# A change to a kernel

A Trainium2 kernel in Tile. Each change is traced through the code before it is run; then its result is given, and at the end why.

## The inputs

From the reference program:

~~~python
kernel_name = 'mk_flamingo_gated_d4_seqx_r8_2cd954'
~~~

The reference program's inputs, by name, type and shape:

~~~text
x: float32 [32, 64, 256]
ctx_2048: float32 [32, 64, 256]
mask_BxS2_bk0: bool [32, 64]
g_xattn: float32 [4]
g_ffn: float32 [4]
L0_ffn_gate_w: float32 [8, 256]
L0_ffn_w1: float32 [8, 256, 176]
L0_ffn_w3: float32 [8, 256, 176]
L0_ffn_w2: float32 [8, 176, 256]
L0_ffn_sw1: float32 [256, 352]
L0_ffn_sw3: float32 [256, 352]
L0_ffn_sw2: float32 [352, 256]
L1_xattn_Wq: float32 [256, 256]
L1_xattn_Wg: float32 [256, 256]
L1_xattn_bg: float32 [256]
L1_xattn_Wkv: float32 [512, 256]
L1_xattn_Wo: float32 [256, 256]
L1_ffn_router_w: float32 [8, 256]
L1_ffn_gate_w: float32 [8, 512, 256]
L1_ffn_up_w: float32 [8, 512, 256]
L1_ffn_down_w: float32 [8, 256, 512]
L2_xattn_Wq: float32 [256, 256]
L2_xattn_Wk: float32 [64, 256]
L2_xattn_Wv: float32 [64, 256]
L2_xattn_Wfc: float32 [256, 256]
L2_xattn_bfc: float32 [256]
L2_ffn_W1: float32 [7, 256, 256]
L2_ffn_Wg: float32 [7, 256, 256]
L2_ffn_W2: float32 [7, 256, 256]
L2_ffn_Ws1: float32 [256, 256]
L2_ffn_Wsg: float32 [256, 256]
L2_ffn_Ws2: float32 [256, 256]
L2_ffn_gate_w: float32 [256, 7]
L2_ffn_gate_b: float32 [7]
L2_ffn_biases: float32 [7]
L3_xattn_decay: float32 []
L3_xattn_W_in: float32 [256, 256]
L3_xattn_b_in: float32 [256]
L3_xattn_W_out: float32 [256, 256]
L3_xattn_b_out: float32 [256]
L3_xattn_gamma: float32 [256]
L3_xattn_beta: float32 [256]
L3_ffn_w1: float32 [1024, 256]
L3_ffn_w2: float32 [256, 1024]
~~~

## The kernel

This version passes the check below. Parts that the changes do not touch are left out, as marked.

~~~python
import math
from contextlib import ExitStack, contextmanager
import concourse.bass as bass
import concourse.tile as tile
from concourse import mybir
from concourse.masks import make_identity
F32 = mybir.dt.float32
F32R = mybir.dt.float32r
F16 = mybir.dt.float16
BF16 = mybir.dt.bfloat16
I32 = mybir.dt.int32
I8 = mybir.dt.int8
# ... lines 13 to 15 left out
AX = mybir.AxisListType
PSUM = bass.MemoryType.PSUM
DRAM = bass.MemoryType.DRAM
P = 128
D = 256
NT = 16
TOK = NT * P
G = 4
GT = NT // G
BIG = 1.0e30
LN_EPS = 1e-5
class K:
    def __init__(self, tc, ctx, a, out, upto=8, only=None):
# ... lines 29 to 31 left out
        self.const = e(tc.tile_pool(name="const", bufs=1))
        self.wk = e(tc.tile_pool(name="wk", bufs=2))
        self.sm = e(tc.tile_pool(name="sm", bufs=4))
        self.ps = e(tc.tile_pool(name="ps", bufs=2, space=PSUM))
        self.dr = e(tc.tile_pool(name="dr", bufs=1, space=DRAM))
    def pool(self, name, bufs=2, side=None):
        return self.tc.tile_pool(name=name, bufs=bufs, reuse_waits="tile", **({"side": side} if side else {}))
# ... lines 39 to 68 left out
    def load_split(self, pool, name, src, parts, cols, eng_hi="act", eng_lo="dve", step=512, dma=None):
# ... lines 70 to 72 left out
        for c0 in range(0, cols, step):
            n = min(step, cols - c0)
            st = self.wk.tile([P, step], F32, name="wstage", tag="wstage", bufs=2)
# ... lines 76 to 78 left out
    def setup(self):
        nc, a, const = self.nc, self.a, self.const
        self.X = const.tile([P, NT, D], F32, name="X")
# ... lines 82 to 91 left out
        self.tg = const.tile([P, 8], F32, name="tg")
# ... lines 93 to 150 left out
    def ln_group(self, g, dst, eng="pool"):
        nc = self.nc
        st = self.sm.tile([P, GT, 6], F32, name="st", tag="st")
# ... lines 154 to 170 left out
        return self.wk.tile([P, GT, D], F32, name="xn", tag="xn", bufs=2)
    def transpose_group(self, pl, xn, split=True, bufs=2):
# ... lines 173 to 187 left out
    def l0x(self):
        nc, a, tc = self.nc, self.a, self.tc
        with self.pool("l0x") as pl:
# ... lines 191 to 207 left out
            nc.vector.tensor_scalar(valg, val, self.tg[:, 0:1], None, ALU.mult)
            for g in range(G):
                xn = self.xn_tile()
                self.ln_group(g, xn)
                th, tl = self.transpose_group(pl, xn)
# ... lines 213 to 222 left out
                for i in range(GT):
                    t = g * GT + i
                    c = slice(i * P, (i + 1) * P)
# ... lines 226 to 230 left out
                    nc.vector.tensor_reduce(mx, s, AX.X, ALU.max)
# ... lines 232 to 235 left out
                    nc.scalar.activation(pr, s, AF.Exp, bias=nm, scale=1.0 / 16.0, accum_out=sm)
# ... lines 237 to 247 left out
                    nc.vector.scalar_tensor_tensor(self.X[:, t, :], o, rsg, self.X[:, t, :], ALU.mult, ALU.add)
    def route(self, keep, sel, E, KK, NB, all_be=False):
        with self.pool("rt", 2, "right") as pl:
            return self.route_in(keep, pl, sel, E, KK, NB, all_be)
    def route_in(self, keep, pl, sel, E, KK, NB, all_be):
        nc, V = self.nc, self.nc.vector
# ... lines 254 to 258 left out
        def bc(x):
            return x.unsqueeze(1).to_broadcast([P, E, NT])
        rev = self.revidx[:, 0:E, :]
        oh = []
        cur = sel
        for k in range(KK):
            m = keep.tile([P, NT], F32, name=f"m{k}", bufs=1)
            V.tensor_reduce(m, over_e(cur), AX.X, ALU.max)
            eq = t3("eq")
            V.tensor_tensor(eq, cur, bc(m), ALU.is_equal)
# ... lines 269 to 271 left out
            V.tensor_reduce(m2, over_e(pr), AX.X, ALU.max)
            o = keep.tile([P, E, NT], F32, name=f"oh{k}", bufs=1)
            V.tensor_tensor(o, pr, bc(m2), ALU.is_equal)
            oh.append((o, m))
            if k < KK - 1:
# ... lines 277 to 279 left out
        ohs = t3("ohs", BF16)
        if KK == 2:
            V.tensor_tensor(ohs, oh[0][0], oh[1][0], ALU.add)
        else:
            o2 = t3("ohs2")
            V.tensor_tensor(o2, oh[0][0], oh[1][0], ALU.add)
            V.tensor_tensor(ohs, o2, oh[2][0], ALU.add)
        rp = self.p_f([P, 2, P])
        flat = ohs.rearrange("p e t -> p (e t)")
# ... lines 289 to 301 left out
        W = (NB + 7) // 8
        R = P if all_be else 1
        eb1 = eb[0:R, 0 : E - 1].unsqueeze(1).to_broadcast([R, W * 8, E - 1])
        ib = self.iota[0:R, 0 : W * 8].unsqueeze(2).to_broadcast([R, W * 8, E - 1])
        ge = pl.tile([R, W * 8, E - 1], F32, name="ge", bufs=1)
        V.tensor_tensor(ge, ib, eb1, ALU.is_ge)
        be = keep.tile([R, W * 8], F32, name="be", bufs=1)
        V.tensor_reduce(be, ge, AX.X, ALU.add)
        bs = pl.tile([1, W, 8], F32, name="bs", bufs=1)
        V.tensor_tensor(
            bs, be[0:1].rearrange("o (w i) -> o w i", i=8), self.pow8.unsqueeze(1).to_broadcast([1, W, 8]), ALU.mult
        )
        wd = pl.tile([1, W], F32, name="wd", bufs=1)
        V.tensor_reduce(wd, bs, AX.X, ALU.add)
        words = keep.tile([1, W], I32, name="words", bufs=1)
        V.tensor_copy(words, wd)
        s1 = t3("s1")
        V.tensor_tensor(fl(s1), fl(inc), rp[:, 1, 0:N], ALU.subtract)
        s2 = t3("s2")
        V.tensor_tensor(fl(s2), fl(s1), rp[:, 0, 0:N], ALU.add)
        s3 = t3("s3")
        bb = base.unsqueeze(2).to_broadcast([P, E, NT])
        V.scalar_tensor_tensor(s3, bb, 128.0, s2, ALU.mult, ALU.add)
        slot = pl.tile([P, KK, NT], F32, name="slot", bufs=1)
        for k in range(KK):
            q = t3(f"q{k}")
            V.tensor_tensor(q, oh[k][0], s3, ALU.mult)
            V.tensor_reduce(slot[:, k, :], over_e(q), AX.X, ALU.add)
        hii = pl.tile([P, KK, NT], I32, name="hii", bufs=1)
        V.tensor_scalar(hii, slot, 1.0 / 128.0, -0.498, ALU.mult, ALU.add)
        hif = pl.tile([P, KK, NT], F32, name="hif", bufs=1)
        V.tensor_copy(hif, hii)
        lof = pl.tile([P, KK, NT], F32, name="lof", bufs=1)
        V.scalar_tensor_tensor(lof, hif, -128.0, slot, ALU.mult, ALU.add)
        pm = self.p_f([P, 2, NB])
        for k in range(KK):
            B = pl.tile([P, NT, 2, NB], F16, name="permB", bufs=2)
            e = B[:, :, 1, :]
            V.tensor_tensor(
                e, self.iota[:, 0:NB].unsqueeze(1).to_broadcast([P, NT, NB]), hif[:, k, :].unsqueeze(2).to_broadcast([P, NT, NB]), ALU.is_equal
            )
            nc.gpsimd.tensor_tensor(B[:, :, 0, :], e, self.tokid1.unsqueeze(2).to_broadcast([P, NT, NB]), ALU.mult)
            if k != 1:
                nc.gpsimd.tensor_scalar(e, e, float(k), 0.0, ALU.mult, ALU.add)
            for t in range(0, NT, 4):
                A = pl.tile([P, 4, P], F16, name="permA", bufs=3)
                V.tensor_tensor(
                    A, self.iota.unsqueeze(1).to_broadcast([P, 4, P]), lof[:, k, t : t + 4].unsqueeze(2).to_broadcast([P, 4, P]), ALU.is_equal
                )
                for i in range(4):
                    nc.tensor.matmul(
                        pm, A[:, i, :], B[:, t + i], start=k == 0 and t + i == 0, stop=k == KK - 1 and t + i == NT - 1
                    )
        pc = pl.tile([P, 2, NB], F32, name="pc", bufs=1)
        V.tensor_copy(pc, pm)
        idx = keep.tile([P, NB], I32, name="idx", bufs=1)
        V.tensor_scalar(idx, pc[:, 0, :], -1.0, 0.0, ALU.add, ALU.max)
        r1 = pl.tile([P, NB], F32, name="r1", bufs=1)
        V.scalar_tensor_tensor(r1, pc[:, 1, :], float(TOK), pc[:, 0, :], ALU.mult, ALU.add)
        r2 = pl.tile([P, NB], F32, name="r2", bufs=1)
# ... lines 362 to 368 stand in the diff
    def put(self, yd, dst, b, ys):
        i = self.nc.gpsimd.indirect_dma_start(yd[:, :], bass.IndirectOffsetOnAxis(ap=dst[:, b : b + 1], axis=0), ys, None)
        i = getattr(i, "ins", i)
        key = f"rows{self._no}"
# ... lines 373 to 388 stand in the diff
        return v[-1] if isinstance(v, tuple) else v
    def block_expert(self, vals, b, strides, emax):
        pe = self.nc.tensor
        g, i = b // 8, b % 8
        r = pe.alloc_register(name=f"be{self.uid()}")
# ... lines 394 to 396 left out
        for s in strides:
            q = pe.alloc_register(name=f"bs{self.uid()}")
# ... lines 399 to 401 left out
    def uid(self):
        self._u = getattr(self, "_u", 0) + 1
        return self._u
    def l0_weights(self, wp):
        nc, a = self.nc, self.a
        sh, sl = self.load_split(wp, "sw", a["l0_sw"], P, 2 * 712)
        s2 = wp.tile([P, 3, D], F32, name="s2")
        nc.sync.dma_start(s2, a["l0_sw2"])
        wh, wl = self.load_split(wp, "w13", a["l0_w13"], P, 8 * 2 * 352)
        w2 = wp.tile([88, 8, 2, D], F32, name="w2")
        nc.sync.dma_start(w2, a["l0_w2"])
        return sh, sl, s2, wh, wl, w2
    def l0f_front(self, pa, pl, weights):
        nc, a = self.nc, self.a
        E, KK, NB = 8, 2, 39
# ... lines 417 to 430 stand in the diff
            th, tl = xT[g]
            m1, o1, o3 = ((104, 0, 360), (128, 104, 456), (128, 232, 584))[c]
# ... lines 433 to 439 left out
            if c == 0:
                lt = pa.tile([P, 512], F32, name="lt")
                nc.scalar.copy(lt[96:104, :], p1[96:104, :])
# ... lines 443 to 445 left out
                V.tensor_copy(lg[:, :, g * GT : (g + 1) * GT].rearrange("p e t -> p t e"), tp)
            s = pa.tile([P, 512], F32, name="ssl", bufs=2)
            nc.scalar.activation(s[0:m3], p1[0:m3], AF.Silu)
            h = pa.tile([P, 512], F32, name="shd", bufs=6)
            V.tensor_tensor(h[0:m3], s[0:m3], p3[0:m3], ALU.mult)
# ... lines 451 to 458 stand in the diff
            for i in range(GT):
                t = g * GT + i
                o = self.p_o([P, D])
                for c in range(3):
# ... lines 463 to 477 stand in the diff
        mm = nc.tensor.matmul
        wqh, wql = self.load_split(pl, "wq", a["l1_wq"], P, 512)
# ... lines 480 to 493 left out
        V.tensor_copy(msk[:, 0:P].rearrange("p (h e) -> p h e", e=16), self.hmask.unsqueeze(2).to_broadcast([P, 8, 16]))
# ... lines 495 to 501 left out
        def kv_part(g):
            for i in range(GT):
# ... lines 504 to 509 left out
                c = slice(0, P)
# ... lines 511 to 520 left out
                nc.scalar.copy(v[:, :, 0:P], kv[:, D:512].rearrange("p (c n) -> p c n", c=2))
                for b in range(2):
                    r = slice(b * 64, (b + 1) * 64)
                    s = self.p_f([P, 2, 136])
                    for c2 in range(2):
                        mm(s[:, c2, :], fk[r, c2 * P : (c2 + 1) * P], v[r, c2, :], start=True, stop=True)
                    km = pl.tile([P, 2, 136], F32, name="kvm", bufs=16)
                    V.tensor_tensor(km, s, msk.unsqueeze(1).to_broadcast([P, 2, 136]), ALU.mult)
                    kvm[t, b] = km
        def q_part(g, pq):
            xn = self.xn_tile()
            self.ln_group(g, xn)
            th, tl = self.transpose_group(pq, xn)
            fq = []
            for m in range(2):
                c = slice(m * P, (m + 1) * P)
# ... lines 537 to 546 left out
            for i in range(GT):
                t = g * GT + i
                c = slice(i * P, (i + 1) * P)
# ... lines 550 to 555 left out
                nc.scalar.activation(tz, z, AF.Tanh, scale=0.5)
                n = self.p_o([P, 2, 136])
                for b in range(2):
                    r = slice(b * 64, (b + 1) * 64)
                    for c2 in range(2):
                        mm(n[r, c2, :], fq[c2][:, i * P + b * 64 : i * P + (b + 1) * 64], kvm[t, b][:, c2, :], start=True, stop=True, tile_position=(0, b * 64))
                dn = self.sm.tile([P, 2, 8], F32, name="dn", tag="dn")
                V.tensor_scalar(dn, n[:, :, P:136], 1e-6, 2.0, ALU.add, ALU.mult)
                rd = self.sm.tile([P, 2, 8], F32, name="rd", tag="rd")
                V.reciprocal(rd, dn)
                at = pq.tile([P, 2, 8, 16], F32, name="at")
                V.tensor_tensor(
                    at, n[:, :, 0:P].rearrange("p c (h e) -> p c h e", e=16), rd.unsqueeze(3).to_broadcast([P, 2, 8, 16]), ALU.mult
# ... lines 569 to 575 left out
                nc.scalar.copy(aT, tp)
# ... lines 577 to 579 left out
                V.scalar_tensor_tensor(self.X[:, t, :], o, self.tg[:, 1:2], self.X[:, t, :], ALU.mult, ALU.add)
        return kv_part, q_part
    def ternary(self, pl, src, n, dst, cols=1024, keep=None, bufs=2):
        nc, V = self.nc, self.nc.vector
        sc = (keep or pl).tile([P, n], F32, name=f"tsc{self.uid()}", bufs=1)
        ps = self.p_f([P, n])
        for i in range(n):
# ... lines 587 to 597 left out
            V.tensor_scalar(dst[:, i, :], q, 1.0, -1.0, ALU.min, ALU.max)
# ... lines 599 to 603 left out
    def l1f_front(self, pa, pl, weights):
        nc, a, tc = self.nc, self.a, self.tc
        E, KK, NB, I = 8, 2, 39, 512
        V, mm = nc.vector, nc.tensor.matmul
# ... lines 608 to 614 stand in the diff
            xn = self.xn_tile()
            self.ln_group(g, xn)
            am = self.sm.tile([P, GT], F32, name="am", tag="am")
            V.tensor_reduce(am, xn, AX.X, ALU.max, apply_absolute_value=True)
            V.tensor_scalar(am, am, 1e-5, None, ALU.max)
            rs = self.sm.tile([P, GT], F32, name="ars", tag="ars")
            V.reciprocal(rs, am)
# ... lines 622 to 633 stand in the diff
                mm(l, rw[:, k, :], xT[:, k, :], start=k == 0, stop=k == 1)
            lt = pa.tile([E, 512], F32, name="lt")
            nc.scalar.copy(lt, l)
            tp = self.p_tp([P, GT, E])
# ... lines 638 to 645 stand in the diff
        V.tensor_tensor(cg[:, 0, :], cg[:, 0, :], scv[:, 1, :], ALU.mult)
        V.tensor_copy(cg[:, 1, :], scv[:, 2, :])
        W8 = be.shape[1]
        eq = pl.tile([P, W8, E], F32, name="beq", bufs=1)
        V.tensor_tensor(
            eq, be.unsqueeze(2).to_broadcast([P, W8, E]), self.iota[:, 0:E].unsqueeze(1).to_broadcast([P, W8, E]), ALU.is_equal
        )
        bsc = pl.tile([P, 2, W8], F32, name="bsc", bufs=1)
        for j in range(2):
# ... lines 655 to 668 stand in the diff
        vals = self.load_words(words, NB)
        wf = wt.rearrange("p a b -> p (a b)")
        st = {}
        L = 3
        for b in range(NB + L):
            if b >= L:
                q = st[b - L]
                t2 = self.p_tp([P, 4, P])
                for c in range(4):
                    nc.tensor.transpose(t2[:, c, :], q["z"][:, c * P : (c + 1) * P], self.ident)
# ... lines 679 to 685 stand in the diff
                    nc.tensor.transpose(tp[:, k, :], xg[:, k * 64 : (k + 1) * 64].bitcast(BF16), self.ident_bf)
                xT = pl.tile([P, 2, P], BF16, name="xbT", bufs=3)
                nc.scalar.copy(xT, tp)
                st[b] = dict(xT=xT, xg=xg)
            if 1 <= b <= NB:
                q = st[b - 1]
                xT, xg = q["xT"], q["xg"]
# ... lines 693 to 701 left out
                nc.scalar.activation(r2, r, AF.Square)
                z = pl.tile([P, 512], F32, name="zz", bufs=3)
# ... lines 704 to 722 stand in the diff
            if b >= L:
                q = st[b - L]
                y = self.p_o([P, D])
                for c in range(4):
                    mm(y, zT[:, c, :], wf[:, bass.ds(q["e1"] + (2048 + c * D), D)], start=c == 0, stop=c == 3)
                ys = pl.tile([P, D], F32, name="ys")
# ... lines 729 to 735 stand in the diff
        V.tensor_tensor(d, ohs[1][1], ohs[0][1], ALU.subtract)
        ex = pl.tile([P, NT], F32, name="wex", bufs=1)
        nc.scalar.activation(ex, d, AF.Exp)
        dn = pl.tile([P, NT], F32, name="wdn", bufs=1)
# ... lines 740 to 748 stand in the diff
        V, mm = nc.vector, nc.tensor.matmul
        R8 = 1.0 / math.sqrt(8.0)
# ... lines 751 to 757 left out
        V.tensor_scalar(bf, bf, self.tg[:, 2:3], None, ALU.mult)
# ... lines 759 to 775 left out
        def kv_part(g):
# ... lines 777 to 788 left out
            nc.scalar.copy(kh[0:64], kv[0:64])
            nc.scalar.copy(kh[64:128], kv[0:64])
            kl = pl.tile([80, 512], F32R, name="kl", bufs=4)
            V.tensor_tensor(kl[0:64], kv[0:64], kh[0:64].bitcast(F32), ALU.subtract)
            V.tensor_copy(kl[64:80], self.onesf[64:80, 0:1].to_broadcast([16, 512]))
            vT = pk.tile([P, 512], F32, name="vT2", bufs=1)
            nc.scalar.copy(vT[64:128], kv[64:128])
# ... lines 796 to 802 left out
            for par in range(2):
                r = slice(par * 64, (par + 1) * 64)
                nc.gpsimd.memset(vb[r, :, :, par * 16 + 8 : par * 16 + 16], 1.0)
                for bp in range(2):
                    V.tensor_copy(vbv[r, :, bp, :, par * 16 : par * 16 + 8], tpv[bp * 64 : bp * 64 + 64, :, :, par, :])
# ... lines 808 to 810 left out
        def tokens(pq, before):
            st, TU = {}, {}
            def queries(u):
                g, h = u // 2, u % 2
                if h == 0:
# ... lines 816 to 818 left out
                    for i in range(GT):
                        x = self.X[:, g * GT + i, :]
                        nc.gpsimd.tensor_tensor(x, x, bf, ALU.add)
                xn = self._xn2
# ... lines 823 to 825 left out
                for k in range(2):
                    for i in range(2):
                        nc.tensor.transpose(tp[:, k, i * P : (i + 1) * P], xn[:, 2 * h + i, k * P : (k + 1) * P], self.ident)
                self.split(tp, th, tl)
                T = pq.tile([P, 4, 4, 64], F32R, name="qT", bufs=2)
                U = pq.tile([80, 4, 4, 64], F32R, name="qU", bufs=2)
                q = self.p_big([P, 2, 256])
                for m in range(2):
                    c = slice(m * P, (m + 1) * P)
                    for k in range(2):
                        self.mm3(q[:, m, :], wqh[:, k, c], wql[:, k, c], th[:, k, :], tl[:, k, :], k == 0, k == 1)
                for jj in range(2):
                    r = slice(jj * 64, jj * 64 + 64)
                    qv = q[r].rearrange("p m (b q) -> p m b q", b=4)
                    v = lambda x: x.rearrange("p b (m j) q -> p m b j q", m=2)[:, :, :, jj, :]
                    nc.scalar.copy(v(T[0:64]), qv)
# ... lines 842 to 844 left out
            def scores(b):
                g, bb = b // 8, b % 8
                c = slice(bb * 64, (bb + 1) * 64)
                T, U = TU[b // 4]
                T, U = T[:, b % 4], U[:, b % 4]
                kb1 = pq.tile([P, 8, 64], F32R, name="kb1", bufs=3)
                kb2 = pq.tile([80, 8, 64], F32R, name="kb2", bufs=3)
                for kb, mk, kk, n in ((kb1, mA, KH, P), (kb2, mB, KL, 80)):
                    nc.gpsimd.tensor_tensor(
                        kb, mk.unsqueeze(2).to_broadcast([n, 8, 64]), kk[g][:, c].bitcast(F32).unsqueeze(1).to_broadcast([n, 8, 64]), ALU.mult
                    )
                mx = self.sm.tile([P, 2, 8], F32, name="mx2", tag="mx2")
                for jp in range(2):
# ... lines 858 to 860 left out
                    V.tensor_reduce(mx[:, jp, :], s, AX.X, ALU.max)
# ... lines 862 to 866 left out
                st[b] = (T, U, kb1, kb2, nm)
            def weights(b):
                T, U, kb1, kb2, nm = st[b]
# ... lines 870 to 872 left out
                nc.scalar.copy(U[64:80], tp.rearrange("r p (j q) -> r (p j) q", j=2))
                pt = pq.tile([P, 4, 4, 64], F32, name="pt", bufs=2)
                for h in range(2):
                    s = self.p_big([P, 2, 4, 64])
                    for i in range(2):
                        gs = slice(2 * (2 * h + i), 2 * (2 * h + i) + 2)
                        mm(s[:, i], kb1[:, gs, :].rearrange("p g k -> p (g k)"), T, start=True, stop=False)
                        mm(s[:, i], kb2[:, gs, :].rearrange("p g k -> p (g k)"), U, start=False, stop=True)
                    nc.scalar.activation(pt[:, 2 * h : 2 * h + 2], s, AF.Exp, scale=R8)
                st[b] = pt
            def values(b):
                g, bb = b // 8, b % 8
                pt = st.pop(b)
# ... lines 886 to 888 left out
                for pr in range(4):
                    r = slice(pr * 32, (pr + 1) * 32)
                    mm(av[r], VB[g][:, bb, pr, :], pt[:, pr], start=True, stop=True, tile_position=(0, pr * 32))
                nc.scalar.copy(self._av[:, :, b % 2, :], av)
                if b % 2:
                    st["av", b // 2] = self._av
            def divide(t):
                av = st.pop(("av", t))
# ... lines 897 to 899 left out
                rd = self.sm.tile([P, 4, 8], F32, name="rd2", tag="rd2")
                V.reciprocal(rd, tp[:, :, :, 8])
                at = pq.tile([P, 8, 4, 8], F32, name="at2", bufs=2)
                V.tensor_tensor(
                    at.rearrange("p g j e -> p j g e"), tp[:, :, :, 0:8], rd.unsqueeze(3).to_broadcast([P, 4, 8, 8]), ALU.mult
                )
                st["at", t] = at
            def out(t):
                at = st.pop(("at", t)).rearrange("p g j e -> p (g j e)")
# ... lines 909 to 912 left out
                nc.scalar.copy(aT, t2)
# ... lines 914 to 916 left out
                V.scalar_tensor_tensor(self.X[:, t, :], o, self.tg[:, 2:3], self.X[:, t, :], ALU.mult, ALU.add)
            NBT = 8 * G
            TU[0] = queries(0)
            for b in range(NBT + 5):
# ... lines 921 to 928 left out
                if b >= 4 and b % 2 == 0 and (b - 4) // 2 < NT:
                    divide((b - 4) // 2)
# ... lines 931 to 937 stand in the diff
        st = {}
        for b in range(NB + 2):
            if b >= 2:
                hm = st[b - 2]["hm"]
                t2 = self.p_tp([CH, 2, P])
                for c in range(2):
                    nc.tensor.transpose(t2[:, c, :], hm[:, c * CH : (c + 1) * CH], self.ident)
# ... lines 945 to 951 stand in the diff
                    nc.tensor.transpose(tp[:, k, :], xg[:, k * P : (k + 1) * P], self.ident)
# ... lines 953 to 959 stand in the diff
                e1, q["e2"] = self.block_expert(vals, b - 1, (4 * I, 2 * D), E - 1)
                h = self.p_big([P, 2 * I])
                for k in range(2):
                    s = bass.ds(e1 + k * 2 * I, 2 * I)
                    self.mm3(h, xh[:, k, :], xl[:, k, :], wh[:, s], wl[:, s], k == 0, k == 1)
                s = pl.tile([P, I], F32, name="bsl", bufs=2)
                nc.scalar.activation(s, h[:, 0:I], AF.Silu)
                hm = pl.tile([P, I], F32, name="bhm", bufs=2)
                V.tensor_tensor(hm, s, h[:, I : 2 * I], ALU.mult)
                q["hm"] = hm
            if b >= 2:
                e2 = st[b - 2]["e2"]
                y = self.p_o([P, D])
# ... lines 973 to 979 stand in the diff
        gh, gl = self.load_split(wp, "g2", a["l2_gw"], P, 16)
        sh, sl = self.load_split(wp, "s2w", a["l2_sw"], P, 1024)
        s2 = wp.tile([P, 2, D], F32, name="s2b", bufs=1)
        nc.sync.dma_start(s2, a["l2_sw2"])
        wh, wl = self.load_split(wp, "e13", a["l2_w13"], P, 7 * 1024)
        return gh, gl, sh, sl, s2, wh, wl
    def l2f_front(self, pa, pl, weights):
        nc, a = self.nc, self.a
        E, KK, NB, I = 7, 3, 54, 256
        V, mm = nc.vector, nc.tensor.matmul
        gh, gl, sh, sl, s2, _, _ = weights
        w2 = pl.tile([P, E * 2 * D], F32, name="e2", bufs=1)
        nc.sync.dma_start(w2, a["l2_w2"])
        gb = pl.tile([P, 2, E], F32, name="gb", bufs=1)
# ... lines 994 to 1007 stand in the diff
            for k in range(2):
                self.mm3(l, ghv[:, k, :], glv[:, k, :], th[:, k, :], tl[:, k, :], k == 0, k == 1)
            lt = pa.tile([8, 512], F32, name="lt")
            nc.scalar.copy(lt, l)
# ... lines 1012 to 1014 left out
            V.tensor_tensor(
                lg[:, :, g * GT : (g + 1) * GT].rearrange("p e t -> p t e"), tp[:, :, 0:E], gb[:, 0, :].unsqueeze(1).to_broadcast([P, GT, E]), ALU.add
# ... lines 1017 to 1019 left out
        ote = lambda x: x.rearrange("p e t -> p t e")
        bce = lambda x: x.unsqueeze(1).to_broadcast([P, E, NT])
        m = pl.tile([P, NT], F32, name="pm", bufs=1)
        V.tensor_reduce(m, ote(lg), AX.X, ALU.max)
        d = t3("pd")
        V.tensor_tensor(d, lg, bce(m), ALU.subtract)
        ex = t3("pe")
        nc.scalar.activation(ex, d, AF.Exp)
        sm = pl.tile([P, NT], F32, name="psm", bufs=1)
        V.tensor_reduce(sm, ote(ex), AX.X, ALU.add)
        rs = pl.tile([P, NT], F32, name="prs", bufs=1)
        V.reciprocal(rs, sm)
        pb = t3("pb")
# ... lines 1033 to 1051 stand in the diff
            for c in range(2):
                p1, p3 = self.p_big([P, 512]), self.p_big([P, 512])
# ... lines 1054 to 1061 left out
            for i in range(GT):
                t = g * GT + i
                o = self.p_o([P, D])
# ... lines 1065 to 1079 stand in the diff
        self.sum_h = keep.tile([32, D], F32R, name="sum_h")
        self.sum_l = keep.tile([32, D], F32R, name="sum_l")
        with self.pool("l3s") as pl:
# ... lines 1083 to 1085 left out
            nc.scalar.activation(kk, kd, AF.Tanh, scale=0.5)
            V.tensor_scalar(kk, kk, 1.0, 0.5, ALU.add, ALU.mult)
            kb = pl.tile([P, 64], F32, name="kb", bufs=1)
            V.tensor_copy(kb, kk.to_broadcast([P, 64]))
# ... lines 1090 to 1100 left out
            V.tensor_reduce(wt, pw, AX.X, ALU.add)
# ... lines 1102 to 1120 left out
            V.tensor_reduce(gs, geo, AX.X, ALU.add)
# ... lines 1122 to 1134 left out
            s1 = lin(u, wi)
            s1b = pl.tile([32, D], F32, name="s1b", bufs=1)
            V.scalar_tensor_tensor(s1b, bi, gs[0:32], s1, ALU.mult, ALU.add)
# ... lines 1138 to 1141 left out
    def l3_prep(self, const):
        nc, a, tc = self.nc, self.a, self.tc
        V = nc.vector
        self.l3_summary(const)
        self.w31 = const.tile([P, 2, 1024], BF16, name="w31")
        self.w32 = const.tile([P, 8, D], BF16, name="w32")
        self.gm = const.tile([P, D], F32, name="gm")
        self.bt = const.tile([P, D], F32, name="bt")
        with self.pool("l3p", 1) as pl:
            f = lambda w: w.rearrange("p a b -> p (a b)").unsqueeze(1)
            self.sc31 = self.ternary(pl, a["l3_w1"], 1, f(self.w31), 2048, keep=const, bufs=1)
            self.sc32 = self.ternary(pl, a["l3_w2"], 1, f(self.w32), 2048, keep=const, bufs=1)
            nc.sync.dma_start(self.gm, a["l3_gamma"].partition_broadcast(P))
            nc.sync.dma_start(self.bt, a["l3_beta"].partition_broadcast(P))
            V.tensor_scalar(self.gm, self.gm, self.tg[:, 3:4], None, ALU.mult)
            V.tensor_scalar(self.bt, self.bt, self.tg[:, 3:4], None, ALU.mult)
            self.ind = const.tile([32, NT, 2], F32, name="ind")
# ... lines 1159 to 1163 left out
    def group_stats(self, y, fast=False):
        V = self.nc.vector
        st = self.sm.tile([P, GT, 6], F32, name="st", tag="st")
        mv = self.sm.tile([P, GT, 2], F32, name="mv", tag="mv")
        for i in range(GT):
            V.bn_stats(st[:, i, :], y[:, i, :])
            V.bn_aggr(mv[:, i, :], st[:, i, :])
# ... lines 1171 to 1175 left out
    def l3(self, before):
        nc, a, tc = self.nc, self.a, self.tc
        V, mm = nc.vector, nc.tensor.matmul
        MAGIC = 12582912.0
        ov = self.out.rearrange("(t p) d -> p t d", p=P)
        with self.pool("l3") as pl:
            def attn(g):
                before(g)
                xg = self.X[:, g * GT : (g + 1) * GT, :]
                rstd, _ = self.group_stats(xg)
                y = pl.tile([P, GT, D], F32, name="y3")
                for i in range(GT):
                    t = g * GT + i
                    ind = pl.tile([32, 2, 64], F32R, name="indt")
                    V.tensor_copy(ind, self.ind[:, t, :].unsqueeze(2).to_broadcast([32, 2, 64]))
# ... lines 1191 to 1194 left out
                    V.scalar_tensor_tensor(y[:, i, :], self.X[:, t, :], rstd[:, i : i + 1], s, ALU.mult, ALU.add)
                r2, n2 = self.group_stats(y)
                for i in range(GT):
                    x = self.X[:, g * GT + i, :]
                    yn = pl.tile([P, D], F32, name="yn", bufs=3)
                    nc.scalar.activation(yn, y[:, i, :], AF.Identity, bias=n2[:, i : i + 1], scale=r2[:, i : i + 1])
                    yg = pl.tile([P, D], F32, name="yg3", bufs=3)
                    nc.gpsimd.tensor_tensor(yg, yn, self.gm, ALU.mult)
                    nc.gpsimd.tensor_tensor(x, x, self.bt, ALU.add)
                    V.tensor_tensor(x, x, yg, ALU.add)
            def norm(g):
                xn = self.xn_tile()
                rstd, nmr = self.group_stats(self.X[:, g * GT : (g + 1) * GT, :])
                for i in range(GT):
                    nc.scalar.activation(
                        xn[:, i, :], self.X[:, g * GT + i, :], AF.Identity, bias=nmr[:, i : i + 1], scale=rstd[:, i : i + 1]
                    )
                am = self.sm.tile([P, GT], F32, name="am", tag="am")
                V.tensor_reduce(am, xn, AX.X, ALU.max, apply_absolute_value=True)
# ... lines 1214 to 1217 left out
                s1 = self.sm.tile([P, GT], F32, name="s31", tag="s31")
                V.tensor_scalar(s1, am, self.sc31, 1.0 / 127.0, ALU.mult, ALU.mult)
                return xn, rs, s1
            def f1(i, xn, rs, s1):
                xq = pl.tile([P, D], F32, name="xq3")
                V.tensor_scalar(xq, xn[:, i, :], rs[:, i : i + 1], MAGIC, ALU.mult, ALU.add)
                tp = self.p_tp([P, 2, P])
                for k in range(2):
                    nc.tensor.transpose(tp[:, k, :], xq[:, k * P : (k + 1) * P], self.ident)
                xT = pl.tile([P, 2, P], BF16, name="xT4")
                nc.scalar.activation(xT, tp, AF.Copy, bias=-MAGIC)
                h = pl.tile([P, 2, 512], F32, name="h3", bufs=3)
                for n in range(2):
# ... lines 1231 to 1233 left out
                    nc.scalar.activation(h[:, n, :], p, AF.Gelu, scale=s1[:, i : i + 1])
# ... lines 1235 to 1240 left out
                ysc = self.sm.tile([P, 1], F32, name="ys3", tag="ys3", bufs=6)
# ... lines 1242 to 1273 left out
    def build(self):
        nc, n = self.nc, self.upto
        R = "right"
# ... lines 1277 to 1329 left out
def layout(inputs):
# ... lines 1331 to 1344 left out
    sw = np.concatenate([sw1[:, 256:], gw.T, sw1[:, :256], sw3[:, 256:], sw3[:, :256]], axis=1)
# ... lines 1346 to 1406 left out
~~~

## The check

Each version is built for the chip and then run in the instruction-level simulator with its race detector on. The run must end, and the outputs must be finite and agree with the reference within bounds. A version can fail by a data race, a semaphore race, a deadlock, NaN or inf, wrong values, a read of memory that it has not written, or a refusal by the build. The simulator fills memory that was never written with NaN and refuses most reads of bytes that still belong to an earlier tile. Tile gives a tile its slot at its first write; tiles of one tag take their slots in the order in which the code first writes them, while other ready work may be reordered; a deadlock over slots is found when the kernel is built.

## Change 1, to the kernel above

~~~diff
--- before.py
+++ after.py
@@ -362,7 +362,10 @@
         V.scalar_tensor_tensor(r2, pc[:, 0, :], 0.5, self.spare[:, 0:NB], ALU.is_lt, ALU.mult)
         dst = keep.tile([P, NB], I32, name="dst", bufs=1)
         V.scalar_tensor_tensor(dst, r1, -1.0, r2, ALU.add, ALU.add)
-        return oh, dst, idx, words, be
+        which = keep.tile([P, NB, KK], F32, name="which", bufs=1)
+        for k in range(KK):
+            V.tensor_scalar(which[:, :, k], pc[:, 1, :], float(k), None, ALU.is_equal)
+        return oh, dst, idx, words, be, which
     def rows_out(self, KK, NB):
         self._no = getattr(self, "_no", 0) + 1
         return self.dr.tile([3 * TOK + NB * P, D], F32, name=f"yd{self._no}")
@@ -373,16 +376,24 @@
         if b:
             self.tc.declare_no_dep(i, group=key, reason="rows of one layer are disjoint")
         self.tc.add_to_no_dep_group(key, i)
-    def combine(self, pl, g, yd, w, KK):
+    def combine(self, pl, g, yd, KK):
         nc = self.nc
         rows = yd[0 : KK * TOK, :].rearrange("(k t p) d -> p k t d", k=KK, p=P)
-        for t in range(g * GT, (g + 1) * GT):
+        ts = slice(g * GT, (g + 1) * GT)
+        if g:
+            for k in range(KK):
+                nc.gpsimd.dma_start(self.X[:, ts, :], rows[:, k, ts, :], accum_op=ALU.add)
+            return
+        for t in range(GT):
             yg = pl.tile([P, KK, D], F32, name="yg", bufs=2)
             nc.sync.dma_start(yg, rows[:, :, t, :])
             for k in range(KK):
-                nc.vector.scalar_tensor_tensor(
-                    self.X[:, t, :], yg[:, k, :], w[:, k, t : t + 1], self.X[:, t, :], ALU.mult, ALU.add
-                )
+                nc.vector.tensor_tensor(self.X[:, t, :], yg[:, k, :], self.X[:, t, :], ALU.add)
+    def slot_weight(self, row, which, b, KK):
+        o = self.sm.tile([P, KK], F32, name="swo", tag="swo")
+        w = self.sm.tile([P, 1], F32, name="sw", tag="sw", bufs=6)
+        self.nc.vector.tensor_tensor_reduce(o, row, which[:, b, :], 1.0, 0.0, ALU.mult, ALU.add, w)
+        return w
     def load_words(self, words, NB):
         W = (NB + 7) // 8
         v = self.nc.values_load_multi_w_load_instructions(words[0:1, 0:W], engines=[self.nc.tensor.engine])
@@ -417,14 +428,14 @@
         V = nc.vector
         sh, sl, s2, _, _, _ = weights
         shv, slv = sh.rearrange("p (k n) -> p k n", k=2), sl.rearrange("p (k n) -> p k n", k=2)
-        xd = self.dr.tile([TOK, D], F32, name="xd0")
+        xd = self.dr.tile([TOK, D + 4], F32, name="xd0")
         xdv = xd.rearrange("(t p) d -> p t d", p=P)
         xT = []
         lg = pl.tile([P, E, NT], F32, name="lg", bufs=1)
         for g in range(G):
             xn = self.xn_tile()
             self.ln_group(g, xn)
-            nc.sync.dma_start(xdv[:, g * GT : (g + 1) * GT, :], xn)
+            nc.sync.dma_start(xdv[:, g * GT : (g + 1) * GT, 0:D], xn)
             xT.append(self.transpose_group(pa, xn, bufs=4))
         hid = {}
         def gemm1(g, c):
@@ -451,8 +462,9 @@
             hid[g, c] = h
         for g in range(G):
             gemm1(g, 0)
-        ohs, dst, idx, words, _ = self.route(pl, lg, E, KK, NB)
+        ohs, dst, idx, words, _, which = self.route(pl, lg, E, KK, NB)
         w = self.top2_weights(pl, ohs, self.tg[:, 4:5])
+        nc.sync.dma_start(xdv[:, :, D : D + KK], w)
         for g in range(G):
             for c in (1, 2):
                 gemm1(g, c)
@@ -463,15 +475,15 @@
                     m = 96 if c == 0 else 128
                     nc.tensor.matmul(o, hid[g, c][0:m, i * P : (i + 1) * P], s2[0:m, c, :], start=c == 0, stop=c == 2)
                 V.scalar_tensor_tensor(self.X[:, t, :], o, self.tg[:, 4:5], self.X[:, t, :], ALU.mult, ALU.add)
-        return xd, dst, idx, words, w
+        return xd, dst, idx, words, which
     def l0f_blocks(self, pl, weights, routed):
         E, KK, NB, I = 8, 2, 39, 176
         _, _, _, wh, wl, w2 = weights
-        xd, dst, idx, words, w = routed
+        xd, dst, idx, words, which = routed
         yd = self.rows_out(KK, NB)
         with self.pool("blk", 2, "right") as bp:
-            self.silu_blocks(bp, E, NB, I, xd, yd, dst, idx, words, wh, wl, w2.rearrange("p e c d -> p (e c d)"))
-        return yd, w, KK
+            self.silu_blocks(bp, E, KK, NB, I, xd, yd, dst, idx, words, which, wh, wl, w2.rearrange("p e c d -> p (e c d)"))
+        return yd, KK
     def l1x(self, pl):
         nc, a = self.nc, self.a
         V = nc.vector
@@ -608,7 +620,7 @@
         wt, sc = weights
         rw = pl.tile([P, 2, E], F32, name="rw", bufs=1)
         nc.sync.dma_start(rw, a["l1_rw"])
-        xd = self.dr.tile([TOK, 130], F32, name="xd1")
+        xd = self.dr.tile([TOK, 132], F32, name="xd1")
         xdv = xd.rearrange("(t p) d -> p t d", p=P)
         lg = pl.tile([P, E, NT], F32, name="lg", bufs=1)
         for g in range(G):
@@ -622,12 +634,14 @@
             V.tensor_scalar(rs, rs, 127.0, None, ALU.mult)
             xq = pa.tile([P, GT, 130], F32, name="xq")
             V.tensor_scalar(xq[:, :, 128:129], am.unsqueeze(2), 1.0 / 127.0, None, ALU.mult)
-            V.memset(xq[:, :, 129:130], 0.0)
+            sx = xq[:, :, 128:129]
+            V.tensor_tensor(xq[:, :, 129:130], sx, sx, ALU.mult)
+            V.tensor_tensor(xq[:, :, 129:130], xq[:, :, 129:130], sx, ALU.mult)
             for i in range(GT):
                 q8 = pa.tile([P, D], I8, name="q8")
                 V.tensor_scalar(q8, xn[:, i, :], rs[:, i : i + 1], None, ALU.mult)
                 V.tensor_copy(xq[:, i, 0:P].bitcast(BF16), q8)
-            nc.sync.dma_start(xdv[:, g * GT : (g + 1) * GT, :], xq)
+            nc.sync.dma_start(xdv[:, g * GT : (g + 1) * GT, 0:130], xq)
             xT = self.transpose_group(pa, xn, split=False, bufs=1)
             l = self.p_big([E, 512])
             for k in range(2):
@@ -638,8 +652,9 @@
             for i in range(GT):
                 nc.tensor.transpose(tp[:, i, :], lt[:, i * P : (i + 1) * P], self.ident[0:E, 0:E])
             V.tensor_copy(lg[:, :, g * GT : (g + 1) * GT].rearrange("p e t -> p t e"), tp)
-        ohs, dst, idx, words, be = self.route(pl, lg, E, KK, NB, all_be=True)
+        ohs, dst, idx, words, be, which = self.route(pl, lg, E, KK, NB, all_be=True)
         w = self.top2_weights(pl, ohs, self.tg[:, 5:6])
+        nc.sync.dma_start(xdv[:, :, 130 : 130 + KK], w)
         cg = pl.tile([P, 2, E], F32, name="cg", bufs=1)
         scv = sc.rearrange("p (e m) -> p m e", m=3)
         V.tensor_tensor(cg[:, 0, :], scv[:, 0, :], scv[:, 0, :], ALU.mult)
@@ -655,14 +670,16 @@
             ep = pl.tile([P, W8, E], F32, name="bep", bufs=1)
             V.tensor_tensor(ep, eq, cg[:, j, :].unsqueeze(1).to_broadcast([P, W8, E]), ALU.mult)
             V.tensor_reduce(bsc[:, j, :], ep, AX.X, ALU.add)
-        return xd, dst, idx, words, w, bsc
+        V.tensor_scalar(bsc[:, 0, :], bsc[:, 0, :], 127.0, None, ALU.mult)
+        V.tensor_scalar(bsc[:, 1, :], bsc[:, 1, :], 1.0 / 127.0, None, ALU.mult)
+        return xd, dst, idx, words, which, bsc
     def l1f_blocks(self, pl, weights, routed):
         nc = self.nc
         E, KK, NB, I = 8, 2, 39, 512
         V, mm = nc.vector, nc.tensor.matmul
         MAGIC = 12582912.0
         wt, _ = weights
-        xd, dst, idx, words, w, bsc = routed
+        xd, dst, idx, words, which, bsc = routed
         bx = ExitStack()
         pl = bx.enter_context(self.pool("blk", 2, "right"))
         yd = self.rows_out(KK, NB)
@@ -679,7 +696,7 @@
                 zT = pl.tile([P, 4, P], BF16, name="zT")
                 nc.scalar.activation(zT, t2, AF.Copy, bias=-MAGIC)
             if b < NB:
-                xg = pl.tile([P, 130], F32, name="xg", bufs=6)
+                xg = pl.tile([P, 132], F32, name="xg", bufs=6)
                 nc.gpsimd.indirect_dma_start(xg, None, xd[:, :], bass.IndirectOffsetOnAxis(ap=idx[:, b : b + 1], axis=0))
                 tp = self.p_tp([P, 2, P], BF16)
                 for k in range(2):
@@ -704,19 +721,17 @@
                 V.tensor_tensor(z, r2, hu, ALU.mult)
                 zm = self.sm.tile([P, 1], F32, name="zm", tag="zm")
                 V.tensor_reduce(zm, z, AX.X, ALU.max, apply_absolute_value=True)
-                sx = xg[:, 128:129]
-                c2 = self.sm.tile([P, 1], F32, name="c2", tag="c2")
-                V.tensor_tensor(c2, sx, sx, ALU.mult)
-                C = self.sm.tile([P, 1], F32, name="cC", tag="cC")
-                V.scalar_tensor_tensor(C, c2, sx, bsc[:, 0, b - 1 : b], ALU.mult, ALU.mult)
-                M = self.sm.tile([P, 1], F32, name="cM", tag="cM")
-                V.tensor_scalar(M, zm, C, 1e-5, ALU.mult, ALU.max)
-                rM = self.sm.tile([P, 1], F32, name="rM", tag="rM")
+                def s1(name, bufs=4):
+                    return self.sm.tile([P, 1], F32, name=name, tag=name, bufs=bufs)
+                C, zC, M, rM, f, y1, ysc = s1("cC"), s1("zC"), s1("cM"), s1("rM"), s1("ff"), s1("y1"), s1("ysc", 6)
+                w = self.slot_weight(xg[:, 130 : 130 + KK], which, b - 1, KK)
+                V.tensor_tensor(C, xg[:, 129:130], bsc[:, 0, b - 1 : b], ALU.mult)
+                V.tensor_tensor(zC, zm, C, ALU.mult)
+                V.tensor_scalar(M, zC, 1.0 / 127.0, 1e-5, ALU.mult, ALU.max)
                 V.reciprocal(rM, M)
-                f = self.sm.tile([P, 1], F32, name="ff", tag="ff")
-                V.tensor_scalar(f, C, rM, 127.0, ALU.mult, ALU.mult)
-                ysc = self.sm.tile([P, 1], F32, name="ysc", tag="ysc")
-                V.tensor_scalar(ysc, M, bsc[:, 1, b - 1 : b], 1.0 / 127.0, ALU.mult, ALU.mult)
+                V.tensor_tensor(f, C, rM, ALU.mult)
+                V.tensor_tensor(y1, M, bsc[:, 1, b - 1 : b], ALU.mult)
+                V.tensor_tensor(ysc, y1, w, ALU.mult)
                 zq = pl.tile([P, 512], F32, name="zq", bufs=3)
                 V.tensor_scalar(zq, z, f, MAGIC, ALU.mult, ALU.add)
                 q["z"], q["ysc"] = zq, ysc
@@ -729,7 +744,7 @@
                 nc.scalar.activation(ys, y, AF.Copy, scale=q["ysc"])
                 self.put(yd, dst, b - L, ys)
         bx.close()
-        return yd, w, KK
+        return yd, KK
     def top2_weights(self, pl, ohs, tg):
         nc, V = self.nc, self.nc.vector
         d = pl.tile([P, NT], F32, name="wd1", bufs=1)
@@ -740,9 +755,9 @@
         V.tensor_scalar(dn, ex, 1.0, None, ALU.add)
         rd = pl.tile([P, NT], F32, name="wrd", bufs=1)
         V.reciprocal(rd, dn)
-        w = self.const.tile([P, 2, NT], F32, name=f"wgt{self.uid()}")
-        V.tensor_scalar(w[:, 0, :], rd, tg, None, ALU.mult)
-        V.tensor_tensor(w[:, 1, :], w[:, 0, :], ex, ALU.mult)
+        w = pl.tile([P, NT, 2], F32, name="wgt", bufs=1)
+        V.tensor_scalar(w[:, :, 0], rd, tg, None, ALU.mult)
+        V.tensor_tensor(w[:, :, 1], w[:, :, 0], ex, ALU.mult)
         return w
     def l2x(self, pl, pk):
         nc, a = self.nc, self.a
@@ -931,7 +946,7 @@
                 if b >= 5 and b % 2 and (b - 5) // 2 < NT:
                     out((b - 5) // 2)
         return kv_part, tokens
-    def silu_blocks(self, pl, E, NB, I, xd, yd, dst, idx, words, wh, wl, w2f):
+    def silu_blocks(self, pl, E, KK, NB, I, xd, yd, dst, idx, words, which, wh, wl, w2f):
         nc, V = self.nc, self.nc.vector
         CH = I // 2
         vals = self.load_words(words, NB)
@@ -945,7 +960,7 @@
                 hT = pl.tile([CH, 2, P], F32, name="bhT", bufs=2)
                 V.tensor_copy(hT, t2)
             if b < NB:
-                xg = pl.tile([P, D], F32, name="xg", bufs=4)
+                xg = pl.tile([P, D + 4], F32, name="xg", bufs=4)
                 nc.gpsimd.indirect_dma_start(xg, None, xd[:, :], bass.IndirectOffsetOnAxis(ap=idx[:, b : b + 1], axis=0))
                 tp = self.p_tp([P, 2, P])
                 for k in range(2):
@@ -953,7 +968,7 @@
                 xh = pl.tile([P, 2, P], F32R, name="xh", bufs=2)
                 xl = pl.tile([P, 2, P], F32R, name="xl", bufs=2)
                 self.split(tp, xh, xl)
-                st[b] = dict(x=(xh, xl))
+                st[b] = dict(x=(xh, xl), w=self.slot_weight(xg[:, D : D + KK], which, b, KK))
             if 1 <= b <= NB:
                 q = st[b - 1]
                 xh, xl = q["x"]
@@ -973,7 +988,7 @@
                 for c in range(2):
                     nc.tensor.matmul(y, hT[:, c, :], w2f[:, bass.ds(e2 + c * D, D)], start=c == 0, stop=c == 1)
                 ys = pl.tile([P, D], F32, name="ys", bufs=2)
-                nc.scalar.copy(ys, y)
+                nc.scalar.activation(ys, y, AF.Copy, scale=st[b - 2]["w"])
                 self.put(yd, dst, b - 2, ys)
     def l2_weights(self, wp):
         nc, a = self.nc, self.a
@@ -994,14 +1009,14 @@
         nc.sync.dma_start(gb[:, 0, :], a["l2_gb"].partition_broadcast(P))
         nc.sync.dma_start(gb[:, 1, :], a["l2_bias"].partition_broadcast(P))
         ghv, glv, shv, slv = [w.rearrange("p (k n) -> p k n", k=2) for w in (gh, gl, sh, sl)]
-        xd = self.dr.tile([TOK, D], F32, name="xd2")
+        xd = self.dr.tile([TOK, D + 4], F32, name="xd2")
         xdv = xd.rearrange("(t p) d -> p t d", p=P)
         lg = pl.tile([P, E, NT], F32, name="lg", bufs=1)
         xT = []
         for g in range(G):
             xn = self.xn_tile()
             self.ln_group(g, xn)
-            nc.sync.dma_start(xdv[:, g * GT : (g + 1) * GT, :], xn)
+            nc.sync.dma_start(xdv[:, g * GT : (g + 1) * GT, 0:D], xn)
             xT.append(self.transpose_group(pa, xn, bufs=4))
             th, tl = xT[g]
             l = self.p_big([8, 512])
@@ -1033,19 +1048,20 @@
         V.tensor_tensor(pb, ex, bce(rs), ALU.mult)
         sel = t3("sel")
         V.tensor_tensor(sel, pb, gb[:, 1, :].unsqueeze(2).to_broadcast([P, E, NT]), ALU.add)
-        ohs, dst, idx, words, _ = self.route(pl, sel, E, KK, NB)
-        w = self.const.tile([P, KK, NT], F32, name="wgt3")
+        ohs, dst, idx, words, _, which = self.route(pl, sel, E, KK, NB)
+        w = pl.tile([P, NT, KK], F32, name="wgt", bufs=1)
         for k in range(KK):
             q = t3("wq")
             V.tensor_tensor(q, ohs[k][0], pb, ALU.mult)
-            V.tensor_reduce(w[:, k, :], ote(q), AX.X, ALU.add)
+            V.tensor_reduce(w[:, :, k], ote(q), AX.X, ALU.add)
         ws = pl.tile([P, NT], F32, name="wsum", bufs=1)
-        V.tensor_tensor(ws, w[:, 0, :], w[:, 1, :], ALU.add)
-        V.tensor_tensor(ws, ws, w[:, 2, :], ALU.add)
+        V.tensor_tensor(ws, w[:, :, 0], w[:, :, 1], ALU.add)
+        V.tensor_tensor(ws, ws, w[:, :, 2], ALU.add)
         rw = pl.tile([P, NT], F32, name="wrec", bufs=1)
         V.reciprocal(rw, ws)
         V.tensor_scalar(rw, rw, self.tg[:, 6:7], None, ALU.mult)
-        V.tensor_tensor(w, w, rw.unsqueeze(1).to_broadcast([P, KK, NT]), ALU.mult)
+        V.tensor_tensor(w, w, rw.unsqueeze(2).to_broadcast([P, NT, KK]), ALU.mult)
+        nc.sync.dma_start(xdv[:, :, D : D + KK], w)
         for g in range(G):
             th, tl = xT[g]
             hid = []
@@ -1065,15 +1081,15 @@
                 for c in range(2):
                     mm(o, hid[c][:, i * P : (i + 1) * P], s2[:, c, :], start=c == 0, stop=c == 1)
                 V.scalar_tensor_tensor(self.X[:, t, :], o, self.tg[:, 6:7], self.X[:, t, :], ALU.mult, ALU.add)
-        return xd, dst, idx, words, w, w2
+        return xd, dst, idx, words, which, w2
     def l2f_blocks(self, pl, weights, routed):
         E, KK, NB, I = 7, 3, 54, 256
         _, _, _, _, _, wh, wl = weights
-        xd, dst, idx, words, w, w2 = routed
+        xd, dst, idx, words, which, w2 = routed
         yd = self.rows_out(KK, NB)
         with self.pool("blk", 2, "right") as bp:
-            self.silu_blocks(bp, E, NB, I, xd, yd, dst, idx, words, wh, wl, w2)
-        return yd, w, KK
+            self.silu_blocks(bp, E, KK, NB, I, xd, yd, dst, idx, words, which, wh, wl, w2)
+        return yd, KK
     def l3_summary(self, keep):
         nc, a, tc = self.nc, self.a, self.tc
         V, mm = nc.vector, nc.tensor.matmul
~~~

### Trace

1. The hunks in order:
 - `route_in` adds `which` [P, NB, KK] F32 in `keep` and returns six values.
 - `combine` drops `w`. For g>0 it issues KK accumulating DMAs into `self.X`, and for g=0 it adds with `tensor_tensor`.
 - `slot_weight` is new, with tags `swo` (4 slots) and `sw` (6 slots).
 - l0: `xd0` goes from D to D+4 columns. `xn` goes to 0:D and `w` to D:D+KK. The returned tuple changes.
 - l1: `xd1` goes from 130 to 132 columns. Column 129 changes from zero to the cube of the scale, and `w` goes to 130:132. `bsc` is scaled by 127 and 1/127.
 - l1 blocks: `xg` is [P, 132], and new small tiles `zC` and `y1` appear. `ysc` now has 6 slots.
 - `top2_weights`: `w` becomes [P, NT, 2] in `pl`, named `wgt`.
 - `silu_blocks`: `xg` is [P, D+4]. The weight is taken at block b and applied at b+2 by an activation scale.
 - l2: `xd2` has D+4 columns, `w` is [P, NT, 3], and the tuples change.

2. `which`. Is `pc[:, 1, :]` exactly k in an occupied slot? For k=0 the multiplier makes `e` 0, k=1 leaves 1, and k=2 gives 2. The matmul picks one token per slot, so the sum is 0, 1 or 2, exact in fp32. An empty slot gives 0, so `which[:, :, 0]` is 1 there. Its row index is `max(-1, 0) = 0`, a real row, and its result goes to a spare row through `r2`. All KK planes are written by the loop before any read. Closed.

3. `combine`, g=0. t runs over 0..3, and `yg` [P, KK, D] is loaded from rows k*2048 + t*128 + p. Adding it unweighted is right only if the rows already carry w, which is checked in steps 6 and 7.

4. `combine`, g=1..3. Source `rows[:, k, ts, :]` and destination `self.X[:, ts, :]` are both [128, 4, 256] fp32, with runs of 1 KiB. Accumulation is allowed on GpSimd's software queue, and there is no cast. The Trainium skill's DMA page warns that an accumulate reads its destination and writes it later, so another write in between is lost, and the second accumulate must wait for the first's semaphore. Here k=0 and k=1 name the same bytes of `X`. They are two traced writes of one tile, and the only no-dependency declaration printed is for `put` into `yd`, under `rows{no}`. Tile therefore records a write-after-write between the two and waits for completion. Earlier `scalar_tensor_tensor` writes of `X` and later `group_stats` reads overlap the same slice and are tracked alike. No destination element is repeated inside one DMA. Closed.

5. Call sites of `combine` stand in left-out lines. The block functions return `(yd, KK)` where they returned `(yd, w, KK)`, so a starred call stays consistent; the caller itself cannot be checked.

6. `slot_weight` in `silu_blocks`. Inputs are `xg[:, D:D+KK]` and `which[:, b, :]`, both [128, KK] in SBUF from partition 0. Output `o` has KK elements and `w` has one. Slots: at b=0 `sw` takes slot 0. At b=2 block 0 is read by the activation while blocks 0, 1 and 2 are live, three of six. At b=6 slot 0 is reused after its reader at b=2, and the last block is read at NB+1. No cycle. The product sum is the weight for the slot's k, because exactly one `which` is 1. The argument order of `tensor_tensor_reduce` cannot be verified from the printed lines.

7. l1 arithmetic. Let s = am/127. Column 129 becomes s² and then s³, in place over exactly equal ranges. Then C = s³·bsc0·127, zC/127 = zm·s³·bsc0, M is its max with 1e-5, and f = C/M, which equals the old `C * rM * 127`. y1 = M·bsc1/127, as before, and `ysc` is y1·w. `ysc` is made at trip b for block b-1 and read at trip b+2. Counted by trips, at most three are live in six slots. `bsc` is scaled after both reductions, so each plane is scaled once. Closed.

8. l1 rows. Columns 0:128, 128, 129 and 130:132 are all written: `xq` fills 0:130 (bitcast copies, then the scale, then the cube) and `w` fills 130:132. 130 + 2 = 132, so a gathered row is full.

9. l0 rows. The tile is `[TOK, D + 4]`, 260 columns. The writes are `xdv[:, g * GT : (g + 1) * GT, 0:D]`, columns 0..255 for g=0..3, and `xdv[:, :, D : D + KK]` with KK=2, columns 256 and 257. Who writes 258 and 259? No printed line does, and the tile belongs to the `dr` pool, fresh under the name `xd0`. For l2, KK=3 writes 256..258, and column 259 remains.

10. Is the gap read? `xg = pl.tile([P, D + 4], ...)` is filled by `indirect_dma_start(xg, None, xd[:, :], ...)`. At b=0 each of 128 partitions fetches all 260 elements of its row, 1040 bytes, the last 8 never written. Does compute consume them? The transposes take 0:256 and `slot_weight` takes 256:258, so no result depends on them. The DMA itself still reads NaN filler and writes it to SBUF. Nothing fills the columns later either; every block b=0..38 repeats this.

11. Does such a read count? The check names a read of memory that the version has not written. The old l1 code cleared its only pad column, `V.memset(xq[:, :, 129:130], 0.0)`, although no printed line used it. That suggests padding carried by a DMA had to be initialised. The new l0 and l2 rows have pads with no such write. Whether a DMA carrying unused filler is refused cannot be settled from the lines.

12. Order of weight store and gather. `w` is stored to `xd` before `silu_blocks` traces the gather, and the gather names `xd[:, :]`, overlapping both stores. Tile puts both ahead of it. The source `wgt` has bufs=1 and one use per layer. Its runs of 8 or 12 bytes are 128·16 = 2048 pieces over 16 engines, far below 65,535. Closed.

13. l2 weights. `ote(q)` reduced over E gives [P, NT] into `w[:, :, k]`. The normaliser broadcasts `rw.unsqueeze(2)` to [P, NT, 3], matching `w`. Values equal the old ones. Space growth is about 1.5 KB per partition in l2, with `const` giving some back.

14. Weighing. Arithmetic, slots and ordering close. The one open fact, present on every schedule, is the gather of columns 258:260 of `xd0`, first met at b=0 of l0, then column 259 of `xd2`. It harms no used value, so a pass stays possible if the simulator tolerates copied filler. The forecast leans to a refusal as a read of never-written memory.

Verdict before the run: it reads memory that it has not written, or goes out of bounds (chance of passing: 44 in 100).

### Result

The version produced NaN or inf.

~~~text
NonfiniteError: xd0_973 has 256 nan elements, 0.7692307692307693% of the runs that the gather moves
~~~

## Trying a fix

Steps 9 and 10 found this. A gather from `xd0` moves 128 rows of 260 elements; unwritten columns 258 and 259 give 128 · 2 = 256 NaN, 256 / 33280 = 0.769 %. Column 259 of `xd2` is the same slip. Rows of `D + KK` columns leave no pad.

~~~diff
--- before.py
+++ after.py
@@ -429,5 +429,5 @@
         sh, sl, s2, _, _, _ = weights
         shv, slv = sh.rearrange("p (k n) -> p k n", k=2), sl.rearrange("p (k n) -> p k n", k=2)
-        xd = self.dr.tile([TOK, D + 4], F32, name="xd0")
+        xd = self.dr.tile([TOK, D + KK], F32, name="xd0")
         xdv = xd.rearrange("(t p) d -> p t d", p=P)
         xT = []
@@ -961,5 +961,5 @@
                 V.tensor_copy(hT, t2)
             if b < NB:
-                xg = pl.tile([P, D + 4], F32, name="xg", bufs=4)
+                xg = pl.tile([P, D + KK], F32, name="xg", bufs=4)
                 nc.gpsimd.indirect_dma_start(xg, None, xd[:, :], bass.IndirectOffsetOnAxis(ap=idx[:, b : b + 1], axis=0))
                 tp = self.p_tp([P, 2, P])
@@ -1010,5 +1010,5 @@
         nc.sync.dma_start(gb[:, 1, :], a["l2_bias"].partition_broadcast(P))
         ghv, glv, shv, slv = [w.rearrange("p (k n) -> p k n", k=2) for w in (gh, gl, sh, sl)]
-        xd = self.dr.tile([TOK, D + 4], F32, name="xd2")
+        xd = self.dr.tile([TOK, D + KK], F32, name="xd2")
         xdv = xd.rearrange("(t p) d -> p t d", p=P)
         lg = pl.tile([P, E, NT], F32, name="lg", bufs=1)
~~~

Stores of `0:D` and `D : D + KK` now fill every column of the 258-column `xd0` and the 259-column `xd2`, and `xg` has the same width, so each gathered row is written. `xd1` already fills 132. Space only shrinks, and fp32 rows need no width in multiples of four. The remaining risk is a fault the first one hid, in the accumulating DMAs of `combine` or the l1 rescaling; a pass is likely. Chance of passing: 83 in 100.

The patched version passed the check.

The pass confirms that the unwritten columns were the fault that stopped the run and that no later one fails this check. This cures it: every gathered byte is now stored first (not run on a chip). Only the spare row width is given up, and no order is added. The `xd2` hunk was not tested alone, so its need rests on the count.

## Why change 1 failed

The deciding rule is that a gather may not move NaN, even into bytes that no instruction uses. It comes from the message; the trace had left it open. Before the change `xd0` and `xd2` had exactly D columns, all stored from `xn`, so a whole-row gather met only written bytes.

By the code a chip would not be harmed: the transposes read columns 0 to 255 and `slot_weight` reads `xg[:, D : D + KK]`, so the pad reaches no result (not run on a chip).

The trace in hindsight. The forecast found the right read but missed how it would be reported: step 14 "leans to a refusal as a read of never-written memory", while the run reported NaN elements in the gathered runs. Steps 9 and 10 hold and decided the cause. Step 11 left open whether copied filler counts; the result settles that it does. Its inference from the old `V.memset(xq[:, :, 129:130], 0.0)` was a guess that pointed the right way. Step 5 rested on left-out callers and step 6 on an unverified argument order of `tensor_tensor_reduce`; both stand unchanged in the patched version, so the check accepts them.

To carry over. When a change widens a DRAM row that a gather fetches whole, count the columns each store fills against the declared width for every layer's KK, because this check reports NaN in unused padding as soon as the gather moves it.
